# A change to a kernel

A Trainium2 kernel in raw Bass. Each change is traced through the code before it is run; then its result is given, and at the end why.

## The inputs

From the reference program:

~~~python
kernel_name = 'mk_hybrid_d2_jaxref_r8_54c0f6'
~~~

The reference program's inputs, by name, type and shape:

~~~text
L0_attn_a_x: float32 [4, 1024, 128]
L0_attn_a_Wqkv: float32 [128, 384]
L0_attn_a_bqkv: float32 [384]
L0_attn_a_Wo: float32 [128, 128]
L0_attn_a_bo: float32 [128]
L0_attn_b_Wqkv: float32 [128, 384]
L0_attn_b_bqkv: float32 [384]
L0_attn_b_r_sigma: float32 []
L0_attn_b_Wproj: float32 [128, 128]
L0_attn_b_bproj: float32 [128]
L0_ffn_W: float32 [8, 128, 128]
L0_ffn_b: float32 [8, 128]
L0_ffn_logits: float32 [8]
L0_ffn_u: float32 [8]
L1_attn_a_Wq: float32 [128, 128]
L1_attn_a_Wk: float32 [128, 128]
L1_attn_a_Wv: float32 [128, 128]
L1_attn_a_u: float32 [16, 8]
L1_attn_a_v: float32 [16, 8]
L1_attn_a_Wo: float32 [128, 128]
L1_attn_a_bo: float32 [128]
L1_attn_b_Wq: float32 [128, 128]
L1_attn_b_bq: float32 [128]
L1_attn_b_Wk: float32 [128, 128]
L1_attn_b_bk: float32 [128]
L1_attn_b_Wv: float32 [128, 128]
L1_attn_b_bv: float32 [128]
L1_attn_b_Wo: float32 [128, 128]
L1_attn_b_bo: float32 [128]
L1_ffn_weight: float32 [128, 128]
L1_ffn_disha: float32 [64, 128]
~~~

## The kernel

This version passes the check below. Parts that the changes do not touch are left out, as marked.

~~~python
from contextlib import ExitStack
import numpy as np
import concourse.bass as bass
from concourse import mybir
F32 = mybir.dt.float32
BF16 = mybir.dt.bfloat16
U16 = mybir.dt.uint16
ALU = mybir.AluOpType
ACT = mybir.ActivationFunctionType
AX = mybir.AxisListType
B, T, C, H, D = 4, 1024, 128, 16, 8
P = 128
NT = T // P
HALF = 512
TURN = 4
TURNS = H // TURN
STAGES = 4
MASKED, RBF, REL, ROPE = range(STAGES)
EPS = 1e-5
SCALE = float(np.float32(1.0) / np.sqrt(np.float32(D)))
NOPS = 8
BIG = -1e30
BASE = 9 * D
RELROWS = 6 * D
# ... lines 25 to 27 left out
STROWS = [BASE + 3, BASE + 6, BASE + RELROWS + 3, BASE + 3]
REC = BASE + RELROWS
NLOAD = [2, 3, 5, 2]
NMAXD = [1, 0, 3, 1]
def halves(s, qt):
    lo = qt * P if s == MASKED else 0
    return [(h, max(lo, h * HALF), (h + 1) * HALF) for h in range(2) if lo < (h + 1) * HALF]
# ... lines 35 to 42 stand in the diff
    out, n = [], 0
    for x in per_stage:
        out.append(n)
        n += x
    return out
# ... lines 48 to 63 stand in the diff
PL0 = before([B * n for n in POOLOPS])
STORES = [18, 18 + 6, 9 + 9 + 6 + 6, 18]
# ... lines 66 to 68 left out
AHEAD_ST, AHEAD_EXP, AHEAD_PV, AHEAD_MAX, AHEAD_EV, AHEAD_OUT = 16, 2, 4, 2, 1, 16
def loads_before(s, slot):
    return 16 * sum(NLOAD[r] * (NTURN + (slot < 2)) for r in range(s))
def maxes_before(s, slot):
    return 16 * sum(NMAXD[r] * (NTURN + (slot < 1)) for r in range(s))
def build(nc, a, k, out):
# ... lines 75 to 79 left out
    with ctx:
        def sb(name, shape, dt=F32):
            return ctx.enter_context(nc.sbuf_tensor(name, shape, dt))
        def ps(name, shape):
            return ctx.enter_context(nc.psum_tensor(name, shape, F32))
        def sem(name):
            return ctx.enter_context(nc.semaphore(name))
        x = sb("x", [P, B, NT, C])
        kst = [sb(f"kst{i}", [P, TURN, T], BF16) for i in range(2)]
        qst = [sb(f"qst{i}", [P, TURN, T], BF16) for i in range(2)]
# ... lines 90 to 95 stand in the diff
        oT = sb("oT", [P, T])
        den = sb("den", [P, T])
# ... lines 98 to 102 left out
        norms = parts[0:H, 2:4].rearrange("h a p t -> h (a p t)").bitcast(F32).rearrange("h (a t) -> h a t", a=3)
        nparts = proj[0:H, 1:4].rearrange("h a t -> h (a t)").bitcast(BF16).rearrange("h (m i t) -> h m i t", m=2, i=3)
        pool_flag = sb("pool_flag", [1, 2])
        tables = sb("tables", [P, 4, T])
        stats = sb("stats", [P, NT, 6])
# ... lines 108 to 114 stand in the diff
        wq = sb("wq", [P, STAGES, C])
        wqp = sb("wqp", [P, 2, C])
        wk = sb("wk", [P, STAGES, C])
        wkp = sb("wkp", [P, C])
        wv = sb("wv", [P, STAGES, C])
# ... lines 120 to 125 left out
        bv = sb("bv", [P, STAGES, C])
        cols = sb("cols", [P, 16])
        pick = sb("pick", [P, 12, NOPS])
        sig2 = sb("sig2", [P, 2])
        ident = sb("ident", [P, P])
# ... lines 131 to 146 stand in the diff
        s_ldm = [sem(f"s_ldm{i}") for i in range(TURN)]
        s_st = sem("s_st")
        s_exp = sem("s_exp")
        s_pv = sem("s_pv")
        s_ev = sem("s_ev")
        s_os = [sem(f"s_os{i}") for i in range(TURN)]
        s_vs = sem("s_vs")
# ... lines 154 to 163 stand in the diff
        s_xb = sem("s_xb")
        s_ep = sem("s_ep")
        s_ex = sem("s_ex")
        ln = {w: {n: sem(f"s_{w}_{n}") for n in ("stat", "aggr", "eps", "rstd", "xn", "tp", "xt")} for w in "fa"}
        s_fb = sem("s_fb")
        s_fp = sem("s_fp")
        s_fx = sem("s_fx")
        s_pp = sem("s_pp")
        s_pe = sem("s_pe")
        s_va = sem("s_va")
        s_pl = sem("s_pl")
        s_rec = sem("s_rec")
        s_tab = sem("s_tab")
        s_x = sem("s_x")
        s_top = sem("s_top")
        s_dv = sem("s_dv")
        s_ac = sem("s_ac")
        s_held = sem("s_held")
        s_fin = sem("s_fin")
# ... lines 183 to 185 left out
        def hold(eng, q, value):
            eng.wait_ge(q, value)
            if not isinstance(value, int):
                eng.sem_inc(s_held, 1)
        NCONST = [0]
        @block.sync
        def _(sp):
            def const(dst, src):
                sp.dma_start(dst, src).then_inc(s_c, 16)
                NCONST[0] += 16
# ... lines 196 to 223 left out
            const(pick[:, 0], rowb(a["L0_ffn_logits"]))
            const(pick[:, 1], rowb(a["L0_ffn_u"]))
            const(pick[:, 2], rowb(k["rank"]))
            const(wf[:, 1], k["ffn_weight_T"])
            const(wadd[:, :], k["disha_twice"])
# ... lines 229 to 238 stand in the diff
                keys, qs = soft_heads(s)
                r = MAXROW[s]
                for slot in range(TURN):
                    if s == RBF:
                        sp.dma_start(keys[BASE + 3:BASE + 6, slot], k["ones3"].bitcast(BF16)).then_inc(s_kc[s], 16)
                        sp.dma_start(qs[BASE:BASE + 3, slot], k["ones3"].bitcast(BF16)).then_inc(s_kc[s], 16)
                    else:
                        sp.dma_start(keys[r:r + 3, slot], k["minus3"].bitcast(BF16)).then_inc(s_kc[s], 16)
                    if s == REL:
                        sp.dma_start(keys[BASE:REC, slot], k["rel_rows"].bitcast(BF16)).then_inc(s_kc[s], 16)
            def load(s, slot, rec):
                keys, qs = soft_heads(s)
# ... lines 251 to 254 left out
                elif s == REL:
                    pairs = [(keys[0:BASE, slot], records_k[rec, 0:BASE]),
                             (qs[0:REC, slot], records_q[rec, 0:REC]),
                             (qst_up[0:BASE, slot], records_q[rec, 0:BASE]),
                             (qst_up[BASE:REC, slot, 0:T - 1], records_h[rec, :, 1:T]),
                             (qst_zero[0:BASE, slot], records_q[rec, 0:BASE])]
                else:
                    pairs = [(keys[0:BASE, slot], records_k[rec, 0:BASE]), (qs[0:BASE, slot], records_q[rec, 0:BASE])]
# ... lines 263 to 269 stand in the diff
            def store_records(s, b, par):
                done = PL0[s] + b * POOLOPS[s]
                lo = par * H
                def rows(t, r, src):
                    sp.dma_start(t[bass.ds(lo, H), r:r + D], src).then_inc(s_rec, 16)
# ... lines 275 to 283 left out
                if s == RBF:
                    for i in range(3):
                        sp.dma_start(records_k[bass.ds(lo, H), BASE + i], nparts[:, 0, i]).then_inc(s_rec, 16)
                        sp.dma_start(records_q[bass.ds(lo, H), BASE + i], nparts[:, 1, i]).then_inc(s_rec, 16)
            def load_outputs(s, b, kE):
# ... lines 289 to 293 left out
                for g in range(4):
                    q = slice(g * 2 * P, (g + 1) * 2 * P)
                    sp.dma_start(oT[:, q], o[:, 32 * g:32 * g + D]).then_inc(s_eld, 16)
                    sp.dma_start(den[:, q], o[:, 32 * g + D:32 * g + D + 1].to_broadcast([H, D, 2 * P])).then_inc(s_eld, 16)
            const_rows(0)
            for s in range(STAGES):
# ... lines 300 to 302 left out
                if s + 1 < STAGES:
                    if s + 1 >= 2:
                        sp.wait_ge(s_st, W0[s] + AHEAD_ST)
                        for n in range(2):
                            sp.wait_ge(s_ld[n], loads_before(s, n))
                        if SOFT[s - 1]:
                            sp.wait_ge(s_ldm[0], maxes_before(s, 0))
                    const_rows(s + 1)
                for n in range(2):
# ... lines 312 to 318 stand in the diff
                        with sp.If(c == 0):
# ... lines 320 to 335 left out
                    for j in range(TURN):
# ... lines 337 to 343 left out
                        sp.wait_ge(s_st, W0[s] + NT * (TURN * g + j - 1) + AHEAD_ST)
                        load(s, (j + 2) % TURN, (g * TURN + (j + 2)) % (2 * H))
                        if j:
# ... lines 347 to 353 stand in the diff
                load_outputs(STAGES - 1, b, 4 * (STAGES - 1) + b)
            for b in range(B):
                sp.wait_ge(s_fx, 2 * (4 * (STAGES - 1) + b + 1))
                sp.dma_start(out[b].rearrange("(t p) c -> p t c", p=P), x[:, b]).then_inc(s_fin, 16)
            sp.wait_ge(s_fin, 16 * B)
            for n in range(2):
                sp.wait_ge(s_ld[n], loads_before(STAGES, n))
# ... lines 361 to 380 stand in the diff
                                       start=True, stop=not diag)
                        if diag:
                            mm = pe.matmul(bank[:, lo - h * HALF:lo - h * HALF + P], identb[:, :], hide_qk[:, :],
# ... lines 384 to 396 stand in the diff
                kk = keys[0:R, slot, kt * P:(kt + 1) * P]
                buf = pst[:, kt % 2]
                pe.wait_ge(s_exp, w - 1 + AHEAD_EXP)
                nq = queries(s, kt)
                for lo in range(0, nq, HALF):
# ... lines 402 to 423 stand in the diff
                if i == 0:
# ... lines 425 to 430 stand in the diff
                        continue
                    last = max(0, 2 * g) if s == MASKED else 0
# ... lines 433 to 442 stand in the diff
                        pe.wait_ge(ln[w]["xn"], NT * (n + 1))
                    else:
                        pe.wait_ge(ln[w]["xt"], 2 * n + 1)
                    for t in range(4):
                        mm = pe.transpose(pm[:, t * P:(t + 1) * P], xn[:, 4 * h + t], ident[:, :])
                    mm.then_inc(ln[w]["tp"], 1)
                pe.wait_ge(ln[w]["xt"], 2 * n + 2)
            def finish(s, b, kE):
                pe.wait_ge(s_eld, 128 * (kE + 1))
                if SOFT[s]:
                    pe.wait_ge(s_at, 4 * sum(SOFT[:s]) + b + 1)
                for h in range(2):
                    if h:
                        pe.wait_ge(s_ex, 2 * kE + 1)
                    for t in range(4):
                        mm = pe.matmul(pm[:, t * P:(t + 1) * P], oT[:, (4 * h + t) * P:(4 * h + t + 1) * P], wo[:, s],
                                       start=True, stop=True)
                    mm.then_inc(s_ep, 1)
                pe.wait_ge(s_ex, 2 * kE + 2)
                layer_norm("f", kE)
                for h in range(2):
                    if h:
                        pe.wait_ge(s_fx, 2 * kE + 1)
                    for t in range(4):
                        mm = pe.matmul(pm[:, t * P:(t + 1) * P], xnT[:, (4 * h + t) * P:(4 * h + t + 1) * P], wf[:, s // 2],
                                       start=True, stop=True)
                    mm.then_inc(s_fp, 1)
                pe.wait_ge(s_fx, 2 * kE + 2)
            def start(s, b, kP):
# ... lines 472 to 475 left out
                for w in ws:
                    for h in range(2):
                        pe.matmul(pm[:, :], w, xnT[:, h * HALF:(h + 1) * HALF], start=True, stop=True).then_inc(s_pp, 1)
                        n = n + 1
                        pe.wait_ge(s_pe, n)
                for h in range(2):
                    for t in range(4):
                        mm = pe.matmul(pm[:, t * P:(t + 1) * P], xnT[:, (4 * h + t) * P:(4 * h + t + 1) * P], wv[:, s],
                                       start=True, stop=True)
                    mm.then_inc(s_pp, 1)
# ... lines 486 to 496 left out
            pe.wait_ge(s_dv, SETUP_DVE)
# ... lines 498 to 527 stand in the diff
                        with pe.If(b == B - 1):
# ... lines 529 to 538 stand in the diff
                            with pe.If(b == B - 1):
                                start(s + 1, 0, 4 * s + 4)
                        pe.nop()
# ... lines 542 to 548 stand in the diff
                            w = w0 + NT * j + i
                            if SOFT[s]:
# ... lines 551 to 583 stand in the diff
        def _(act):
            def stage_values(slot, par, h, need=None):
                nc.scalar.activation(vst[:, slot, :, 0:D], values[:, par, :, bass.ds(h * D, D)] if not isinstance(h, int)
                                     else values[:, par, :, h * D:(h + 1) * D], ACT.Copy).then_inc(s_vs, 1)
            def take_out(s, g, j):
                act.wait_ge(s_pv, W0[s] + NT * (TURN * g + j + 1) + AHEAD_PV)
                act.wait_ge(s_os[j], 16 * (NTURN * s + g) + AHEAD_OUT)
                nc.scalar.activation(osb[:, j], ppv[:, 0:2 * P], ACT.Copy).then_inc(s_ev, 1)
            def layer_norm(w, n):
                for h in range(2):
                    act.wait_ge(ln[w]["tp"], 2 * n + h + 1)
                    nc.scalar.activation(xnT[:, h * HALF:(h + 1) * HALF], pm[:, :], ACT.Copy).then_inc(ln[w]["xt"], 1)
            def start(s, b, kP, par):
# ... lines 597 to 602 left out
                dst = {0: [[(1, 0)], [(0, 1)]], 1: [[(1, 3)], [(0, 2)]], 2: [[(1, 4), (2, 5)], [(3, 6)], [(0, None)]],
                       3: [[(1, 7)], [(2, 9)], [(0, 8)], [(3, 10)]]}[s]
                for targets in dst:
                    for h in range(2):
                        n = n + 1
                        act.wait_ge(s_pp, n)
                        for slot, col in targets:
                            o = proj[:, slot, h * HALF:(h + 1) * HALF]
                            if col is None:
                                ins = nc.scalar.activation(o, pm[:, :], ACT.Copy)
                            else:
                                ins = nc.scalar.activation(o, pm[:, :], ACT.Identity, bias=cols[:, col:col + 1])
                        ins.then_inc(s_pe, 1)
# ... lines 616 to 620 left out
                if s == RBF:
                    for m in range(2):
                        for h in range(2):
                            n = n + 1
                            act.wait_ge(s_pp, n)
                            nc.scalar.activation(norms[:, m, h * HALF:(h + 1) * HALF], pm[0:H, :], ACT.Copy).then_inc(s_pe, 1)
# ... lines 627 to 629 left out
            nc.scalar.activation(pick[:, 5], pick[:, 4], ACT.Ln, scale=-1.0).then_inc(s_ac, 1)
            act.wait_ge(s_dv, 7)
            nc.scalar.activation(pick[:, 6], pick[:, 3], ACT.Exp).then_inc(s_ac, 1)
# ... lines 633 to 638 left out
            for s in range(STAGES):
                scale = sig2[:, 1:2] if s == RBF else SCALE
                with act.Fori(0, B) as b, act.Fori(0, TURNS) as c:
# ... lines 642 to 656 left out
                    with act.If(c == TURNS - 1):
                        if s + 1 < STAGES:
                            hold(act, s_va, 4 * s + b + 2)
                        else:
                            with act.If(b < B - 1):
                                hold(act, s_va, 4 * s + b + 2)
                        act.nop()
                    w0 = W0[s] + g * NT * TURN
                    nxt = (g + 1) % (2 * TURNS)
# ... lines 666 to 679 stand in the diff
                    take_out(s, g, TURN - 1)
                    stage_values(TURN - 1, nxt // TURNS, (nxt % TURNS) * TURN + (TURN - 1))
            for b in range(1, B):
# ... lines 683 to 732 stand in the diff
                    dve.bn_stats(stats[:, t], xb[:, t]).then_inc(ln[w]["stat"], 1)
                hold(dve, ln[w]["stat"], NT * (n + 1))
# ... lines 735 to 761 left out
            dve.memset(vst[:, :, :, :], 0.0).then_inc(s_dv, 1)
            dve.memset(half_pow[:, :], -0.5).then_inc(s_dv, 1)
            dve.memset(mx[:, :, :], 3.0 * BIG).then_inc(s_dv, 1)
            dve.memset(qst_up[:, :, :], 0.0).then_inc(s_dv, 1)
            dve.memset(qst_zero[:, :, :], 0.0).then_inc(s_dv, 1)
            dve.wait_ge(s_dv, 5)
            dve.memset(vst[:, :, :, D:D + 1], 1.0).then_inc(s_dv, 1)
# ... lines 769 to 772 left out
            dve.tensor_reduce(pick[:, 7, 1:2], pick[:, 0], AX.X, ALU.max).then_inc(s_top, 1)
# ... lines 774 to 776 left out
            dve.tensor_reduce(pick[:, 7, 0:1], pick[:, 6], AX.X, ALU.add).then_inc(s_dv, 1)
# ... lines 778 to 782 left out
            dve.tensor_reduce(pick[:, 10, 0:1], pick[:, 9], AX.X, ALU.max).then_inc(s_dv, 1)
# ... lines 784 to 788 left out
            dve.tensor_reduce(pick[:, 10, 0:1], pick[:, 11], AX.X, ALU.max).then_inc(s_dv, 1)
# ... lines 790 to 794 left out
            for e in range(1, NOPS):
                dve.wait_ge(s_dv, 15 + 2 * e)
                for dst, src in ((wf[:, 0], wcand[:, e]), (bff[:, :], bcand[:, e])):
                    dve.scalar_tensor_tensor(out=dst, in0=src, scalar=pick[:, 11, e:e + 1], in1=dst, op0=ALU.mult,
                                             op1=ALU.add).then_inc(s_dv, 1)
            dve.tensor_tensor(wf[:, 1], wf[:, 1], wadd[:, :], ALU.add).then_inc(s_dv, 1)
            dve.tensor_scalar(sig2[:, 1:2], sig2[:, 0:1], 2.0, None, ALU.mult).then_inc(s_dv, 1)
# ... lines 802 to 815 stand in the diff
                        if s > 0:
# ... lines 817 to 821 left out
                    with dve.If(c == 1):
# ... lines 823 to 826 left out
                        if s + 1 < STAGES:
                            with dve.If(b == B - 1):
                                dve.wait_ge(s_fx, 2 * 4 * s + 2)
                                layer_norm("a", 4 * s + 4, 0)
# ... lines 831 to 851 stand in the diff
        def _(pool):
            def inverse_deviation(w, n):
                hold(pool, ln[w]["aggr"], NT * (n + 1))
# ... lines 855 to 857 left out
            def wide(row):
                return row.unsqueeze(1).to_broadcast([P, NT, C])
            def finish(s, b, kE):
                xb = x[:, b]
                pool.tensor_tensor(xb, xb, wide(bo[:, s]), ALU.add).then_inc(s_xb, 1)
                inverse_deviation("f", kE)
                if s < 2:
                    hold(pool, ln["f"]["xn"], NT * (kE + 1))
                    pool.tensor_tensor(xb, xb, wide(bff[:, :]), ALU.add).then_inc(s_fb, 1)
            def start(s, b, kP, par):
# ... lines 868 to 870 left out
                def step(ins):
                    ins.then_inc(s_pl, 1)
# ... lines 873 to 882 left out
                K, Q, X, Y = (proj[:, i] for i in range(4))
# ... lines 884 to 928 left out
def bf16_bits(v):
    u = np.ascontiguousarray(v, np.float32).view(np.uint32)
    return ((u + 0x7FFF + ((u >> 16) & 1)) >> 16).astype(np.uint16)
def bf16_parts(v):
    out, rest = [], np.array(v, np.float32)
    for _ in range(3):
# ... lines 935 to 938 left out
def shape_constants():
# ... lines 940 to 946 left out
    def every_head(rows):
        return np.tile(rows, (H, 1)).astype(f)
    tables = np.stack([every_head(own_sin[:, :T]), every_head(swap_cos[:, :T]),
# ... lines 950 to 955 stand in the diff
        "tables": tables,
        "rel_rows": np.concatenate([key_parts[p] for p in KPARTS6]),
        "ones3": bf16_bits(np.ones((3, T), f)),
        "minus3": bf16_bits(-np.ones((3, T), f)),
# ... lines 960 to 971 stand in the diff
    w = v.reshape(*v.shape[:-1], -1, 2, D // 2)
# ... lines 973 to 1002 left out
~~~

## The check

Each version is built for the chip and then run in the instruction-level simulator with its race detector on. The run must end, and the outputs must be finite and agree with the reference within bounds. A version can fail by a data race, a semaphore race, a deadlock, NaN or inf, wrong values, a read of memory that it has not written, or a refusal by the build. The simulator fills memory that was never written with NaN and refuses most reads of bytes that still belong to an earlier tile.

## Change 1, to the kernel above

~~~diff
--- before.py
+++ after.py
@@ -35,8 +35,11 @@
 def queries(s, kt):
     return (kt + 1) * P if s == MASKED else T
 FIRST = [(0, qt) for qt in range(8)] + [(1, qt) for qt in range(4)]
-FILL = [sum(len(halves(s, qt)) for _, qt in FIRST) for s in range(STAGES)]
-PERTURN = [TURN * sum(len(halves(s, qt)) for qt in range(8)) for s in range(STAGES)]
+def banks(s, qt):
+    return len(halves(s, qt)) + (s == REL)
+FILL = [sum(banks(s, qt) for _, qt in FIRST) + 1 for s in range(STAGES)]
+PERHEAD = [sum(banks(s, qt) for qt in range(8)) + 1 for s in range(STAGES)]
+PERTURN = [TURN * n for n in PERHEAD]
 SOFT = [s != RBF for s in range(STAGES)]
 NTURN = B * TURNS
 def before(per_stage):
@@ -48,16 +51,10 @@
 S0 = before([(FILL[s] + NTURN * PERTURN[s]) * SOFT[s] for s in range(STAGES)])
 M0 = before([(1 + B * H) * SOFT[s] for s in range(STAGES)])
 W0 = [s * B * H * NT for s in range(STAGES)]
-def copies(qt):
-    return 3 if qt == 3 else 2
 def ahead(j, i):
     return ((j + 1) % TURN, 4 + i) if i < 4 else ((j + 2) % TURN, i - 4)
-CPFILL = sum(copies(qt) for _, qt in FIRST)
-CP_QK, CP_KQ, CPTURN = {}, {}, 0
-for _j in range(TURN):
-    for _i in range(NT):
-        CP_QK[_j, _i] = CPTURN = CPTURN + copies(ahead(_j, _i)[1])
-        CP_KQ[_j, _i] = CPTURN = CPTURN + 2
+TO_MAX = [sum(banks(s, ahead(0, i)[1]) for i in range(6)) + 1 for s in range(STAGES)]
+FIRST_TO_MAX = [sum(banks(s, qt) for qt in range(8)) + 1 for s in range(STAGES)]
 GROUPS = [6, 10, 8, 10]
 G0 = before([B * n for n in GROUPS])
 POOLOPS = [8 + 1, 8 + 1 + 2 + 8, 16 + 6, 8 + 6 + 1]
@@ -90,6 +87,7 @@
         qst_up = sb("qst_up", [P, TURN, T], BF16)
         qst_zero = sb("qst_zero", [P, TURN, T], BF16)
         probs = sb("probs", [P, 4, T])
+        probs_x = sb("probs_x", [P, 4, 2 * P])
         vst = sb("vst", [P, TURN, NT, 32])
         values = sb("values", [P, 2, NT, C])
         osb = sb("osb", [P, TURN, 2 * P])
@@ -108,7 +106,7 @@
         meanvar = sb("meanvar", [P, NT, 2])
         rstd = sb("rstd", [P, 2, NT])
         half_pow = sb("half_pow", [P, NT])
-        mx = sb("mx", [P, TURN, 2 * NT])
+        mx = sb("mx", [P, TURN, 3 * NT])
         mfull = sb("mfull", [P, 3, NT])
         mparts = sb("mparts", [P, 3, NT], BF16)
         mrow = sb("mrow", [3 * NT, P], BF16)
@@ -131,16 +129,16 @@
         identb = sb("identb", [P, P], BF16)
         hide_qk = sb("hide_qk", [P, P], BF16)
         hide_kq = sb("hide_kq", [P, P], BF16)
-        up_qk = sb("up_qk", [P, P], U16)
-        zero_qk = sb("zero_qk", [P, P + 1], U16)
-        up_kq = sb("up_kq", [P, P], U16)
-        zero_kq = sb("zero_kq", [P, P], U16)
+        low_qk = sb("low_qk", [P, P + 1], BF16)
+        low_kq = sb("low_kq", [P, P + 1], BF16)
+        up_qk = sb("up_qk", [P, P], BF16)
+        up_kq = sb("up_kq", [P, P], BF16)
+        off_diag = sb("off_diag", [P, P], BF16)
         neghalf = sb("neghalf", [P, H])
         pst = ps("pst", [P, 2, T])
         pmax = ps("pmax", [P, 2, HALF])
         ppv = ps("ppv", [P, HALF])
         pm = ps("pm", [P, HALF])
-        pmb = pm[:, :].bitcast(BF16)
         s_c = sem("s_c")
         s_kc = [sem(f"s_kc{i}") for i in range(STAGES)]
         s_ld = [sem(f"s_ld{i}") for i in range(TURN)]
@@ -154,10 +152,6 @@
         s_s = sem("s_s")
         s_sm = sem("s_sm")
         s_mc = sem("s_mc")
-        s_mt = sem("s_mt")
-        s_mr = sem("s_mr")
-        s_dg = sem("s_dg")
-        s_cp = sem("s_cp")
         s_eld = sem("s_eld")
         s_rc = sem("s_rc")
         s_at = sem("s_at")
@@ -229,10 +223,9 @@
             const(sig2[:, 0:1], a["L0_attn_b_r_sigma"].to_broadcast([P, 1]))
             const(ident[:, :], k["ident"])
             const(neghalf[:, :], k["neghalf"])
-            for dst, n in ((identb, "ident_bf"), (hide_qk, "hide_qk"), (hide_kq, "hide_kq")):
+            for dst, n in ((identb, "ident_bf"), (hide_qk, "hide_qk"), (hide_kq, "hide_kq"), (low_qk, "low_qk"),
+                           (low_kq, "low_kq"), (up_qk, "up_qk"), (up_kq, "up_kq"), (off_diag, "off_diag")):
                 const(dst[:, :], k[n].bitcast(BF16))
-            for dst, n in ((up_qk, "up_qk"), (zero_qk, "zero_qk"), (up_kq, "up_kq"), (zero_kq, "ident_int")):
-                const(dst[:, :], k[n])
             for n in range(4):
                 const(tables[:, n], k["tables"][n])
             def const_rows(s):
@@ -263,7 +256,7 @@
                 for dst, src in pairs:
                     sp.dma_start(dst, src).then_inc(s_ld[slot], 16)
             def place_max(s, slot, count):
-                sp.wait_ge(s_mr, count)
+                sp.wait_ge(s_sm, count + AHEAD_MAX)
                 r = MAXROW[s]
                 for dst in ([qst[s % 2]] if s != REL else [qst[0], qst_up, qst_zero]):
                     sp.dma_start(dst[r:r + 3, slot], mrow[:, :]).then_inc(s_ldm[slot], 16)
@@ -312,7 +305,7 @@
                     sp.wait_ge(s_st, W0[s] + AHEAD_ST)
                     load(s, n, n)
                 if SOFT[s]:
-                    place_max(s, 0, M0[s] + 1)
+                    place_max(s, 0, S0[s] + FIRST_TO_MAX[s])
                 with sp.Fori(0, B) as b, sp.Fori(0, TURNS) as c:
                     g = b * TURNS + c
                     if s > 0:
@@ -347,7 +340,7 @@
                             sp.wait_ge(s_ev, B * H * s + TURN * g + j + AHEAD_EV)
                             sp.dma_start(heads_out[g * TURN + (j - 1)], osb[:, j - 1]).then_inc(s_os[j - 1], 16)
                         if SOFT[s]:
-                            place_max(s, (j + 1) % TURN, M0[s] + TURN * g + j + 2)
+                            place_max(s, (j + 1) % TURN, S0[s] + FILL[s] + g * PERTURN[s] + (j * PERHEAD[s] + TO_MAX[s]))
                     sp.wait_ge(s_ev, B * H * s + TURN * g + TURN + AHEAD_EV)
                     sp.dma_start(heads_out[g * TURN + (TURN - 1)], osb[:, TURN - 1]).then_inc(s_os[TURN - 1], 16)
             for b in range(1, B):
@@ -361,20 +354,23 @@
             sp.wait_ge(s_ldm[0], maxes_before(STAGES, 0))
         @block.tensor
         def _(pe):
-            def scores_qk(s, slot, qt, v, n):
+            def scores_qk(s, slot, qt, v, n, odd):
                 keys, qs = soft_heads(s)
                 R = SROWS[s]
                 q = slice(qt * P, (qt + 1) * P)
                 for h, lo, hi in halves(s, qt):
                     pe.wait_ge(s_sm, v + (n + 1))
-                    bank = pmax[:, n % 2]
+                    bank = pmax[:, (n + odd) % 2]
                     if s == REL:
                         cut = min(max((qt + 1) * P, lo), hi)
-                        segs = [(qst[0], lo, cut), (qst_up, cut, hi)]
-                        for qq, p0, p1 in segs:
+                        m0, m1 = max(qt * P, lo), min((qt + 1) * P + 1, hi)
+                        for qq, p0, p1 in ((qst[0], lo, cut), (qst_up, cut, hi)):
                             if p1 > p0:
                                 mm = pe.matmul(bank[:, p0 - h * HALF:p1 - h * HALF], qq[0:R, slot, q],
-                                               keys[0:R, slot, p0:p1], start=True, stop=True)
+                                               keys[0:R, slot, p0:p1], start=p0 == lo, stop=p1 == hi and m1 <= m0)
+                        if m1 > m0:
+                            mm = pe.matmul(bank[:, m0 - h * HALF:m1 - h * HALF], identb[:, :],
+                                           low_qk[:, m0 - qt * P:m1 - qt * P], start=False, stop=True)
                     else:
                         diag = s == MASKED and lo == qt * P
                         mm = pe.matmul(bank[:, lo - h * HALF:hi - h * HALF], qs[0:R, slot, q], keys[0:R, slot, lo:hi],
@@ -384,13 +380,17 @@
                                            start=False, stop=True)
                     mm.then_inc(s_s, 1)
                     n += 1
+                if s == REL:
+                    pe.wait_ge(s_sm, v + (n + 1))
+                    bank = pmax[:, (n + odd) % 2]
+                    m = P if qt < NT - 1 else P - 1
+                    pe.matmul(bank[:, 0:P], qst_up[0:R, slot, q], keys[0:R, slot, q], start=True, stop=False)
+                    pe.matmul(bank[:, 0:P], identb[:, :], up_qk[:, :], start=False, stop=False)
+                    pe.matmul(bank[:, P:P + m], qs[0:BASE, slot, q], keys[0:BASE, slot, qt * P + 1:qt * P + 1 + m],
+                              start=False, stop=False)
+                    pe.matmul(bank[:, P:P + m], identb[:, :], off_diag[:, 0:m], start=False, stop=True).then_inc(s_s, 1)
+                    n += 1
                 return n
-            def diag_qk(slot, qt):
-                q = slice(qt * P, (qt + 1) * P)
-                n = P + 1 if qt < NT - 1 else P
-                pe.matmul(pm[:, 0:P], qst_up[0:REC, slot, q], kst[0][0:REC, slot, q], start=True, stop=True)
-                pe.matmul(pm[:, P:P + n], qst[0][0:BASE, slot, q], kst[0][0:BASE, slot, qt * P:qt * P + n],
-                          start=True, stop=True).then_inc(s_dg, 1)
             def scores_kq(s, slot, kt, w):
                 keys, qs = soft_heads(s)
                 R = STROWS[s]
@@ -402,22 +402,29 @@
                     hi = min(lo + HALF, nq)
                     if s == REL:
                         cut = min(max(kt * P, lo), hi)
+                        first = kt * P - 1
+                        m0, m1 = max(first, lo), min((kt + 1) * P, hi)
                         for qq, p0, p1 in ((qst_up, lo, cut), (qst[0], cut, hi)):
                             if p1 > p0:
-                                mm = pe.matmul(buf[:, p0:p1], kk, qq[0:R, slot, p0:p1], start=True, stop=True)
+                                mm = pe.matmul(buf[:, p0:p1], kk, qq[0:R, slot, p0:p1], start=p0 == lo,
+                                               stop=p1 == hi and m1 <= m0)
+                        if m1 > m0:
+                            mm = pe.matmul(buf[:, m0:m1], identb[:, :], low_kq[:, m0 - first:m1 - first],
+                                           start=False, stop=True)
                     else:
                         diag = s == MASKED and hi == nq
                         mm = pe.matmul(buf[:, lo:hi], kk, qs[0:R, slot, lo:hi], start=True, stop=not diag)
                         if diag:
                             mm = pe.matmul(buf[:, nq - P:nq], identb[:, :], hide_kq[:, :], start=False, stop=True)
+                if s == REL:
+                    pe.wait_ge(s_exp, w + AHEAD_EXP)
+                    c = 1 if kt == 0 else 0
+                    alt = pm[:, 2 * P:4 * P]
+                    pe.matmul(alt[:, c:P], kk, qst_zero[0:R, slot, kt * P - 1 + c:(kt + 1) * P - 1], start=True, stop=False)
+                    pe.matmul(alt[:, c:P], identb[:, :], off_diag[:, c:P], start=False, stop=False)
+                    pe.matmul(alt[:, P:2 * P], kk, qst_up[0:R, slot, kt * P:(kt + 1) * P], start=False, stop=False)
+                    mm = pe.matmul(alt[:, P:2 * P], identb[:, :], up_kq[:, :], start=False, stop=True)
                 mm.then_inc(s_st, 1)
-            def diag_kq(slot, kt):
-                R = STROWS[REL]
-                kk = kst[0][0:R, slot, kt * P:(kt + 1) * P]
-                c = 1 if kt == 0 else 0
-                pe.matmul(pm[:, 0:P], kk, qst_up[0:R, slot, kt * P:(kt + 1) * P], start=True, stop=True)
-                pe.matmul(pm[:, P + c:2 * P], kk, qst_zero[0:R, slot, kt * P - 1 + c:(kt + 1) * P - 1],
-                          start=True, stop=True).then_inc(s_dg, 1)
             def pv(s, j, i, w, N):
                 kt = NT - 1 - i
                 pe.wait_ge(s_exp, w + 1 + AHEAD_EXP)
@@ -425,6 +432,15 @@
                     pe.wait_ge(s_ev, N + AHEAD_EV)
                     pe.wait_ge(s_vs, N + 1)
                 nq = queries(s, kt)
+                def alternatives():
+                    first = kt * P
+                    spans = [(first, P, 2 * P), (first, 1, P)] + ([(first - 1, 0, 1)] if kt else [])
+                    for q, c0, c1 in spans:
+                        g, at = q // (2 * P), q % (2 * P)
+                        pe.matmul(ppv[32 * g:32 * g + 32, at:at + c1 - c0], vst[:, j, kt, :], probs_x[:, i % 4, c0:c1],
+                                  start=False, stop=False, tile_position=(0, 32 * g))
+                if s == REL and i > 0:
+                    alternatives()
                 for g in range(4):
                     n = min(2 * P, nq - g * 2 * P)
                     if n <= 0:
@@ -433,10 +449,15 @@
                     mm = pe.matmul(ppv[32 * g:32 * g + 32, 0:n], vst[:, j, kt, :],
                                    probs[:, i % 4, g * 2 * P:g * 2 * P + n],
                                    start=(i == 0), stop=(kt == last), tile_position=(0, 32 * g))
+                if s == REL and i == 0:
+                    alternatives()
                 mm.then_inc(s_pv, 1)
-            def turn_max(s, count):
-                pe.wait_ge(s_mc, 5 * count)
-                pe.transpose(pmb[0:3 * NT, 0:P], mparts[:, :, :].rearrange("p a t -> p (a t)"), identb[:, :]).then_inc(s_mt, 1)
+            def turn_max(count, v, n, odd):
+                pe.wait_ge(s_mc, 6 * count)
+                pe.wait_ge(s_sm, v + (n + 1))
+                pe.transpose(pmax[:, (n + odd) % 2].bitcast(BF16)[0:3 * NT, 0:P], mparts[:, :, :].rearrange("p a t -> p (a t)"),
+                             identb[:, :]).then_inc(s_s, 1)
+                return n + 1
             def layer_norm(w, n):
                 for h in range(2):
                     if h == 0:
@@ -498,30 +519,17 @@
             start(0, 0, 0)
             for s in range(STAGES):
                 pe.wait_ge(s_kc[s], KC[s])
-                v = cp = 0
+                v = 0
                 if SOFT[s]:
                     for n, qt in FIRST:
                         if qt == 0:
                             pe.wait_ge(s_ld[n], loads_before(s, n) + 16 * NLOAD[s])
-                        v = scores_qk(s, n, qt, S0[s], v)
-                        if s == REL:
-                            if cp:
-                                pe.wait_ge(s_cp, cp)
-                            if n == 1 and qt == 0:
-                                pe.wait_ge(s_mr, M0[s] + 1)
-                            diag_qk(n, qt)
-                            cp += copies(qt)
+                        v = scores_qk(s, n, qt, S0[s], v, S0[s] % 2)
                         if n == 0 and qt == 7:
-                            if s == REL:
-                                pe.wait_ge(s_cp, cp)
-                            turn_max(s, M0[s] + 1)
+                            v = turn_max(M0[s] + 1, S0[s], v, S0[s] % 2)
                 with pe.Fori(0, B) as b, pe.Fori(0, TURNS) as c:
                     g = b * TURNS + c
                     with pe.If(c == 0):
-                        if SOFT[s]:
-                            pe.wait_ge(s_mr, M0[s] + TURN * g + 1)
-                        if s == REL:
-                            pe.wait_ge(s_cp, CPFILL + CPTURN * g)
                         if s > 0:
                             with pe.If(b < B - 1):
                                 finish(s - 1, (b + 1) % B, 4 * s + b - 3)
@@ -529,10 +537,6 @@
                             finish(s, 0, 4 * s)
                         pe.nop()
                     with pe.If(c == 1):
-                        if SOFT[s]:
-                            pe.wait_ge(s_mr, M0[s] + TURN * g + 1)
-                        if s == REL:
-                            pe.wait_ge(s_cp, CPFILL + CPTURN * g)
                         with pe.If(b < B - 1):
                             start(s, (b + 1) % B, 4 * s + b + 1)
                         if s + 1 < STAGES:
@@ -542,7 +546,6 @@
                     v0 = S0[s] + FILL[s] + g * PERTURN[s]
                     v = 0
                     w0 = W0[s] + g * NT * TURN
-                    cp0 = CPFILL + g * CPTURN
                     for j in range(TURN):
                         n = TURN * g + j
                         for i in range(NT):
@@ -551,33 +554,20 @@
                                 slot, qt = ahead(j, i)
                                 if i == 4:
                                     pe.wait_ge(s_ld[slot], loads_before(s, slot) + 16 * NLOAD[s] * (g + (j + 2) // TURN + 1))
-                                v = scores_qk(s, slot, qt, v0, v)
-                                if s == REL:
-                                    pe.wait_ge(s_cp, cp0 + (CP_QK[j, i] - copies(qt)))
-                                    if i == 6:
-                                        pe.wait_ge(s_mr, M0[s] + n + 2)
-                                    diag_qk(slot, qt)
+                                v = scores_qk(s, slot, qt, v0, v, (S0[s] + FILL[s]) % 2)
                             if i == 0:
                                 if SOFT[s]:
                                     pe.wait_ge(s_ldm[j], maxes_before(s, j) + 16 * NMAXD[s] * (g + 1))
                                 else:
                                     pe.wait_ge(s_ld[j], loads_before(s, j) + 16 * NLOAD[s] * (g + 1))
                             scores_kq(s, j, NT - 1 - i, w)
-                            if s == REL:
-                                pe.wait_ge(s_cp, cp0 + CP_QK[j, i])
-                                diag_kq(j, NT - 1 - i)
                             if SOFT[s] and i == 5:
-                                if s == REL:
-                                    pe.wait_ge(s_cp, cp0 + CP_KQ[j, i])
-                                else:
-                                    pe.wait_ge(s_mr, M0[s] + n + 1)
-                                turn_max(s, M0[s] + n + 2)
+                                v = turn_max(M0[s] + n + 2, v0, v, (S0[s] + FILL[s]) % 2)
                             if NT * j + i >= 2:
                                 jj, ii = divmod(NT * j + i - 2, NT)
                                 pv(s, jj, ii, w - 2, B * H * s + TURN * g + jj)
                     for ii in (NT - 2, NT - 1):
                         pv(s, TURN - 1, ii, w0 + NT * (TURN - 1) + ii, B * H * s + TURN * g + TURN - 1)
-            pe.wait_ge(s_mr, M0[-1] + 1 + B * H)
             for b in range(1, B):
                 finish(STAGES - 1, b, 4 * (STAGES - 1) + b)
         @block.scalar
@@ -666,14 +656,16 @@
                     for j in range(TURN):
                         for i in range(NT):
                             w = w0 + NT * j + i
-                            if s == REL:
-                                act.wait_ge(s_cp, CPFILL + g * CPTURN + CP_KQ[j, i])
-                            else:
-                                act.wait_ge(s_st, w + 1 + AHEAD_ST)
+                            act.wait_ge(s_st, w + 1 + AHEAD_ST)
                             act.wait_ge(s_pv, w - 3 + AHEAD_PV)
                             nq = queries(s, NT - 1 - i)
-                            nc.scalar.activation(probs[:, i % 4, 0:nq], pst[:, (NT - 1 - i) % 2, 0:nq], ACT.Exp,
-                                                 scale=scale).then_inc(s_exp, 1)
+                            ins = nc.scalar.activation(probs[:, i % 4, 0:nq], pst[:, (NT - 1 - i) % 2, 0:nq], ACT.Exp,
+                                                       scale=scale)
+                            if s == REL:
+                                alt = slice(1 if i == NT - 1 else 0, 2 * P)
+                                ins = nc.scalar.activation(probs_x[:, i % 4, alt], pm[:, 2 * P:4 * P][:, alt], ACT.Exp,
+                                                           scale=scale)
+                            ins.then_inc(s_exp, 1)
                             if j and i == 1:
                                 take_out(s, g, j - 1)
                                 stage_values(j - 1, nxt // TURNS, (nxt % TURNS) * TURN + (j - 1))
@@ -683,50 +675,40 @@
                 layer_norm("f", 4 * (STAGES - 1) + b)
         @block.vector
         def _(dve):
-            def reduce_qk(s, slot, qt, v, n, cp, dg):
-                if s == REL:
-                    h = qt // 4
-                    at = qt * P - h * HALF
-                    to = P + 1 if qt % 4 < 3 else P
-                    spans = [(pmax[:, h, at:at + P], up_qk[:, :], pm[:, 0:P]),
-                             (pmax[:, h, at:at + to], zero_qk[:, 0:to], pm[:, P:P + to])]
-                    if qt == 3:
-                        spans.append((pmax[:, 1, 0:1], zero_qk[:, P:P + 1], pm[:, 2 * P:2 * P + 1]))
-                    hold(dve, s_dg, dg + 1)
-                    for m, (dst, mask, src) in enumerate(spans):
-                        dve.copy_predicated(dst, mask, src).then_inc(s_cp, 1)
-                        hold(dve, s_cp, cp + (m + 1))
+            def reduce_qk(s, slot, qt, v, n, odd):
                 for h, lo, hi in halves(s, qt):
                     dve.wait_ge(s_s, v + (n + 1))
-                    dve.tensor_reduce(mx[:, slot, h * NT + qt:h * NT + qt + 1], pmax[:, n % 2, lo - h * HALF:hi - h * HALF],
+                    dve.tensor_reduce(mx[:, slot, h * NT + qt:h * NT + qt + 1], pmax[:, (n + odd) % 2, lo - h * HALF:hi - h * HALF],
+                                      AX.X, ALU.max).then_inc(s_sm, 1)
+                    n += 1
+                if s == REL:
+                    m = P if qt < NT - 1 else P - 1
+                    dve.wait_ge(s_s, v + (n + 1))
+                    dve.tensor_reduce(mx[:, slot, 2 * NT + qt:2 * NT + qt + 1], pmax[:, (n + odd) % 2, 0:P + m],
                                       AX.X, ALU.max).then_inc(s_sm, 1)
                     n += 1
                 return n
-            def split_max(slot, count, v):
-                n = 5 * (count - 1)
+            def split_max(s, slot, count, v):
+                n = 6 * (count - 1)
+                third = 2 * NT if s == REL else 0
                 dve.wait_ge(s_sm, v + AHEAD_MAX)
-                dve.tensor_tensor(mfull[:, 0], mx[:, slot, 0:NT], mx[:, slot, NT:2 * NT], ALU.max).then_inc(s_mc, 1)
+                dve.tensor_tensor(mfull[:, 2], mx[:, slot, 0:NT], mx[:, slot, NT:2 * NT], ALU.max).then_inc(s_mc, 1)
                 dve.wait_ge(s_mc, n + 1)
+                dve.tensor_tensor(mfull[:, 0], mfull[:, 2], mx[:, slot, third:third + NT], ALU.max).then_inc(s_mc, 1)
+                dve.wait_ge(s_mc, n + 2)
                 dve.tensor_copy(mparts[:, 0], mfull[:, 0]).then_inc(s_mc, 1)
-                dve.wait_ge(s_mc, n + 2)
+                dve.wait_ge(s_mc, n + 3)
                 dve.tensor_tensor(mfull[:, 1], mfull[:, 0], mparts[:, 0], ALU.subtract).then_inc(s_mc, 1)
-                dve.wait_ge(s_mc, n + 3)
+                dve.wait_ge(s_mc, n + 4)
                 dve.tensor_copy(mparts[:, 1], mfull[:, 1]).then_inc(s_mc, 1)
-                dve.wait_ge(s_mc, n + 4)
+                dve.wait_ge(s_mc, n + 5)
                 dve.tensor_tensor(mparts[:, 2], mfull[:, 1], mparts[:, 1], ALU.subtract).then_inc(s_mc, 1)
-            def copy_max(s, count, slot, landed):
-                dve.wait_ge(s_mt, count)
+            def copy_max(slot, landed, v, n, odd):
+                dve.wait_ge(s_s, v + (n + 1))
                 if landed is not None:
                     dve.wait_ge(s_ldm[slot], landed)
-                dve.tensor_copy(mrow[:, :], pmb[0:3 * NT, 0:P]).then_inc(s_mr, 1)
-            def patch_kq(kt, cp, dg):
-                buf = pst[:, kt % 2]
-                c = 1 if kt == 0 else 0
-                hold(dve, s_dg, dg + 1)
-                dve.copy_predicated(buf[:, kt * P:(kt + 1) * P], up_kq[:, :], pm[:, 0:P]).then_inc(s_cp, 1)
-                hold(dve, s_cp, cp + 1)
-                dve.copy_predicated(buf[:, kt * P - 1 + c:(kt + 1) * P - 1], zero_kq[:, c:P], pm[:, P + c:2 * P])\
-                    .then_inc(s_cp, 1)
+                dve.tensor_copy(mrow[:, :], pmax[:, (n + odd) % 2].bitcast(BF16)[0:3 * NT, 0:P]).then_inc(s_sm, 1)
+                return n + 1
             def layer_norm(w, n, b):
                 xb = x[:, b]
                 for t in range(NT):
@@ -802,14 +784,13 @@
             dve.wait_ge(s_x, 16 * B)
             layer_norm("a", 0, 0)
             for s in range(STAGES):
-                v = cp = 0
+                v = 0
                 if SOFT[s]:
-                    for m, (n, qt) in enumerate(FIRST):
-                        v = reduce_qk(s, n, qt, S0[s], v, cp, m)
-                        cp += copies(qt)
+                    for n, qt in FIRST:
+                        v = reduce_qk(s, n, qt, S0[s], v, S0[s] % 2)
                         if n == 0 and qt == 7:
-                            split_max(0, M0[s] + 1, S0[s] + v)
-                            copy_max(s, M0[s] + 1, 0, maxes_before(s, 0) or None)
+                            split_max(s, 0, M0[s] + 1, S0[s] + v)
+                            v = copy_max(0, maxes_before(s, 0) or None, S0[s], v, S0[s] % 2)
                 with dve.Fori(0, B) as b, dve.Fori(0, TURNS) as c:
                     g = b * TURNS + c
                     with dve.If(c == 0):
@@ -831,21 +812,17 @@
                         dve.nop()
                     v0 = S0[s] + FILL[s] + g * PERTURN[s]
                     v = 0
-                    cp0 = CPFILL + g * CPTURN
-                    dg0 = len(FIRST) + 2 * NT * TURN * g
                     for j in range(TURN):
                         n = TURN * g + j
                         for i in range(NT):
                             if not SOFT[s]:
                                 continue
                             slot, qt = ahead(j, i)
-                            v = reduce_qk(s, slot, qt, v0, v, cp0 + (CP_QK[j, i] - copies(qt)), dg0 + 2 * (NT * j + i))
+                            v = reduce_qk(s, slot, qt, v0, v, (S0[s] + FILL[s]) % 2)
                             if i == 3:
-                                split_max(slot, M0[s] + n + 2, v0 + v)
-                            if s == REL:
-                                patch_kq(NT - 1 - i, cp0 + CP_QK[j, i], dg0 + (2 * (NT * j + i) + 1))
+                                split_max(s, slot, M0[s] + n + 2, v0 + v)
                             if i == 5:
-                                copy_max(s, M0[s] + n + 2, j, maxes_before(s, j) + 16 * NMAXD[s] * (g + 1))
+                                v = copy_max(j, maxes_before(s, j) + 16 * NMAXD[s] * (g + 1), v0, v, (S0[s] + FILL[s]) % 2)
             for b in range(1, B):
                 finish(STAGES - 1, b, 4 * (STAGES - 1) + b)
         @block.gpsimd
@@ -950,6 +927,8 @@
                        every_head(own_sin[:, T:]), every_head(swap_cos[:, T:]),
                        every_head(np.concatenate([cos, cos])[:, :T]), every_head(np.concatenate([-sin, sin])[:, :T])])
     key_parts = bf16_parts(np.concatenate([cos[:, :T], sin[:, :T]]).astype(f))
+    def hide(where):
+        return bf16_bits(np.where(where, f(BIG), f(0)))
     i = np.arange(P)
     wide = np.arange(P + 1)
     return {
@@ -960,12 +939,13 @@
         "rank": np.arange(NOPS, 0, -1).astype(f),
         "ident": np.eye(P, dtype=f),
         "ident_bf": bf16_bits(np.eye(P, dtype=f)),
-        "ident_int": np.eye(P, dtype=np.uint16),
-        "hide_qk": bf16_bits(np.where(i[None, :] < i[:, None], f(BIG), f(0))),
-        "hide_kq": bf16_bits(np.where(i[:, None] < i[None, :], f(BIG), f(0))),
-        "up_qk": (i[None, :] >= i[:, None] + 2).astype(np.uint16),
-        "zero_qk": (wide[None, :] == i[:, None] + 1).astype(np.uint16),
-        "up_kq": (i[:, None] >= i[None, :] + 2).astype(np.uint16),
+        "hide_qk": hide(i[None, :] < i[:, None]),
+        "hide_kq": hide(i[:, None] < i[None, :]),
+        "low_qk": hide((wide[None, :] > i[:, None]) & ((wide[None, :] < P) | (i[:, None] == P - 1))),
+        "low_kq": hide((wide[None, :] - 1 < i[:, None]) & ((wide[None, :] > 0) | (i[:, None] == 0))),
+        "up_qk": hide(i[None, :] < i[:, None] + 2),
+        "up_kq": hide(i[:, None] < i[None, :] + 2),
+        "off_diag": hide(i[None, :] != i[:, None]),
         "neghalf": np.where(i[:, None] // D == np.arange(H)[None, :], f(-0.5), f(0)).astype(f),
     }
 def swap_halves(v):
~~~

### Trace

1. Hunks, in order.
   - `banks`, `FILL`, `PERHEAD`, `PERTURN`: the numbering of `s_s`/`s_sm` changes. `TO_MAX` and `FIRST_TO_MAX` are new; the `copies`/`CP_*` tables go.
   - SBUF: `probs_x` is added, `mx` grows to 3*NT, and the U16 masks become five BF16 additive masks. `pmb`, `s_mt`, `s_mr`, `s_dg`, `s_cp` go.
   - SP: mask constants change, and `place_max` waits on `s_sm`.
   - PE: `scores_qk` adds masks and an extra `pmax` bank. `scores_kq` adds masks and `pm[:, 256:512]`. `pv` adds `alternatives`. `turn_max` transposes into `pmax`. Both diag functions and their waits go.
   - ACT: a second Exp goes into `probs_x`.
   - DVE: a third reduce, a six-step `split_max`, `copy_max` from `pmax`, and no patches.
   - Host: masks are built by `hide`.

2. Counts. MASKED has two halves for qt 0..3 and one for 4..7, so FILL = 20+1 = 21, PERHEAD = 13, PERTURN = 52. REL: 37, 25, 100. ROPE: 25, 17, 68. S0 = 0, 853, 853, 2490. Could bank parity slip? Fill uses `S0[s] % 2` and the loop uses `(S0[s] + FILL[s]) % 2`, and PERTURN is even, so the bank is always the absolute item number mod 2. Stage 0 ends at 21+832 = 853, which is S0[2]. PE and DVE add one at the same places: after qt 7 of head 0, and after i = 5. PE runs `scores_kq` between, which makes no `s_s` item. The parity closes.

3. Bank reuse. PE waits `s_sm >= v + (n + 1)` with an offset of 2, so item n-2 has been consumed. The transpose obeys the same wait and `copy_max` raises `s_sm` only after reading. No PE write meets a DVE read in one bank, the collision that the Trainium skill's PSUM page warns of.

4. `place_max` counts. Fill of stage 0: 12 reduces, then copy is item 13, and `FIRST_TO_MAX[0]` = 13. Loop, MASKED, j=0: qt 4,5,6,7,0,1 gives 4+4 = 8, plus the copy = 9 = `TO_MAX[0]`. For j=3 it is 3*13+9 = 48, and two more qt of two banks reach 52. REL: 6*3+1 = 19, with 3*25+19 = 94, then 6 more give 100. The wait therefore means that `mrow` has been written.

5. Can `copy_max` holding a `pmax` bank deadlock PE? In the loop it waits for `s_ldm[j]` at (g+1) placements. PE waited for exactly that at i = 0 before reaching i = 5. The placement for slot j came from head n-1's item (or fill), already issued. At stage fill, `maxes_before(s, 0)` is 17 placements, the last of which depends on the previous stage's last head, whose PE work precedes the fill. No cycle.

6. `split_max`. `mfull[:, 2]` is written, then `s_mc >= n+1`, then `mfull[:, 0]`, and each dependent operation waits for its producer up to n+5. PE waits 6*count. Next count's writes to `mparts` follow `copy_max`, which waited for the transpose. For other stages `third = 0` reads the first part again. The memset covers `mx[:, :, :]`. The RAW hazard of the Vector page is met by the waits.

7. Masks, QK. Output row i, column k. `low_qk` hides k > i inside the block, and column P only for i = 127, where k = i+1. For qt=3, h=0: m0=384, m1=512. For h=1: m0=512, m1=513, `low_qk[:, 128:129]`. For qt=7, h=1: m0=896, m1=1024. The extra bank keeps k >= i+2 through `up_qk`, and k = i+1 through `off_diag`, with m=127 for qt=7. The reduce reads 0:P+m, all written.

8. Masks, KQ. kt=4: lo=0 gives m0=511, m1=512, `low_kq[:, 0:1]`. lo=512 gives 512..640, `low_kq[:, 1:129]`. kt=0: m0=0, `low_kq[:, 1:129]`. kt=3, lo=512: m0=m1=512, none. In `pm`, the zero part has q = kt*P-1+col, and `off_diag` keeps k = q+1. `up_kq` keeps k >= q+2. Every pair is counted once.

9. Start flags. Is some second segment added to stale data? `start=p0 == lo` on the first segment clears the written bits of the whole bank on every quadrant written (Trainium skill, PSUM page), and the next segment overwrites clear bits. With cut == lo the first segment is absent and the second has p0 == lo. In `pm` and the extra bank the second half has `start=False` after a clearing start. These close. The bf16 transpose leaves bits clear, and the next item there starts with True.

10. `pm` ownership. `scores_kq` waits `s_exp >= w + 2`, so exps up to w-1, both activations of each, are finished. The waits on Exp w-1 itself are for kq w-1 and pv w-5, both issued earlier. At a turn's end `pv` waits for the last exp, so `finish` and `start` may write `pm` without the removed `s_mr`/`s_cp` waits, which guarded the old transpose and patches. The tail of `start` is left out. Its readers had to be done before the old transpose into `pm` too, which no `s_mr` wait supplied.

11. ACT. Only the second Exp increments `s_exp`. ScalarE is a strict FIFO, and `start` already puts the increment on the last of several activations. At kt=0 `alt` starts at 1, the first column PE wrote.

12. `pv`. Spans for kt=3: (384, 128..256), (384, 1..128), (383, 0..1). The groups are g=1 at 128, 128, 127. Widths fit 256. kt=0 has two spans, so `probs_x` column 0 is not read. For i=0, `mm` is the last main matmul, while `alternatives()` comes after it. Does `s_pv` fire too early? ACT rewrites `probs_x[:, 0]` at w+4, and also waits for `s_st` of kq w+4. That matmul is issued after pv w (pv w follows kq w+2), and matmuls complete in program order by the TensorE page. `take_out` waits for i=7. The gap closes. For i=0 the main matmuls start every quadrant first; for i>0 alternatives accumulate on set bits.

13. Circle through `s_ev`. pv(i=0) of head j, issued at i=2, needs `take_out(j-1)`. That follows exp i=1 and needs the last pv of head j-1, issued at i=1. kq at i=2 waits exp i=1 only. No circle.

14. Operands. The bf16 transpose goes into a bf16 view of a PSUM bank, as before. Matmuls of one column and 129 columns are within a bank. PSUM is 4+2+1+1 = 8 banks. SBUF grows by about 4.5 KB; the visible tiles with estimates for omitted ones come near 204 KB of about 212,800 bytes, and an exact total cannot be formed.

15. Constants: `NCONST` counts the eight bf16 loads itself. All masks are finite at -1e30, so Exp yields 0.

16. Nothing failed. The riskiest access is ACT's rewrite of `probs_x[:, 0]` after an early `s_pv`, closed by `act.wait_ge(s_st, w + 1 + AHEAD_ST)`. Remaining doubt lies in the SBUF total and omitted lines. The forecast is a pass.

Verdict before the run: it passes the check (chance of passing: 77 in 100).

### Result

The version passed the check.

## Why change 1 passed

A near version failed with a data race:

~~~text
PsumBankConflict: PSUM bank conflict (core 0): Activation READ(pm) and the earlier PE WRITE(pm) both use PSUM bank 7, partitions 0-31, and nothing orders them: the earlier instruction is PE instruction #7564 and engine Activation is only synchronized with PE instructions through #7563.
Prior Instruction I-3734 :  PE Matmult wait:S[s_mc]>=R[PE_tmp_3731] out=[dt.bfloat16@pm_set:[[1024, 24], [1, 128]]] in=[dt.bfloat16@identb_set:[[128, 128], [1, 128]], dt.bfloat16@mparts_set:[[24, 128], [1, 24]]] start_tensor_calc=True stop_tensor_calc=True is_transpose=True tile_size=(128, 32) tile_position=(0, 0)  update:S[s_mt]++1
[cut]
~~~

From that version to this one (the hunks that bear on the fault; 15 others are left out):

~~~diff
--- before.py
+++ after.py
@@ -38,6 +38,7 @@
 def banks(s, qt):
     return len(halves(s, qt)) + (s == REL)
-FILL = [sum(banks(s, qt) for _, qt in FIRST) for s in range(STAGES)]
-PERTURN = [TURN * sum(banks(s, qt) for qt in range(8)) for s in range(STAGES)]
+FILL = [sum(banks(s, qt) for _, qt in FIRST) + 1 for s in range(STAGES)]
+PERHEAD = [sum(banks(s, qt) for qt in range(8)) + 1 for s in range(STAGES)]
+PERTURN = [TURN * n for n in PERHEAD]
 SOFT = [s != RBF for s in range(STAGES)]
 NTURN = B * TURNS
@@ -137,5 +140,4 @@
         ppv = ps("ppv", [P, HALF])
         pm = ps("pm", [P, HALF])
-        pmb = pm[:, :].bitcast(BF16)
         s_c = sem("s_c")
         s_kc = [sem(f"s_kc{i}") for i in range(STAGES)]
@@ -361,5 +361,5 @@
                 for h, lo, hi in halves(s, qt):
                     pe.wait_ge(s_sm, v + (n + 1))
-                    bank = pmax[:, n % 2]
+                    bank = pmax[:, (n + odd) % 2]
                     if s == REL:
                         cut = min(max((qt + 1) * P, lo), hi)
@@ -453,7 +453,10 @@
                     alternatives()
                 mm.then_inc(s_pv, 1)
-            def turn_max(s, count):
+            def turn_max(count, v, n, odd):
                 pe.wait_ge(s_mc, 6 * count)
-                pe.transpose(pmb[0:3 * NT, 0:P], mparts[:, :, :].rearrange("p a t -> p (a t)"), identb[:, :]).then_inc(s_mt, 1)
+                pe.wait_ge(s_sm, v + (n + 1))
+                pe.transpose(pmax[:, (n + odd) % 2].bitcast(BF16)[0:3 * NT, 0:P], mparts[:, :, :].rearrange("p a t -> p (a t)"),
+                             identb[:, :]).then_inc(s_s, 1)
+                return n + 1
             def layer_norm(w, n):
                 for h in range(2):
@@ -564,6 +563,5 @@
                             scores_kq(s, j, NT - 1 - i, w)
                             if SOFT[s] and i == 5:
-                                pe.wait_ge(s_mr, M0[s] + n + 1)
-                                turn_max(s, M0[s] + n + 2)
+                                v = turn_max(M0[s] + n + 2, v0, v, (S0[s] + FILL[s]) % 2)
                             if NT * j + i >= 2:
                                 jj, ii = divmod(NT * j + i - 2, NT)
@@ -707,9 +704,10 @@
                 dve.wait_ge(s_mc, n + 5)
                 dve.tensor_tensor(mparts[:, 2], mfull[:, 1], mparts[:, 1], ALU.subtract).then_inc(s_mc, 1)
-            def copy_max(s, count, slot, landed):
-                dve.wait_ge(s_mt, count)
+            def copy_max(slot, landed, v, n, odd):
+                dve.wait_ge(s_s, v + (n + 1))
                 if landed is not None:
                     dve.wait_ge(s_ldm[slot], landed)
-                dve.tensor_copy(mrow[:, :], pmb[0:3 * NT, 0:P]).then_inc(s_mr, 1)
+                dve.tensor_copy(mrow[:, :], pmax[:, (n + odd) % 2].bitcast(BF16)[0:3 * NT, 0:P]).then_inc(s_sm, 1)
+                return n + 1
             def layer_norm(w, n, b):
                 xb = x[:, b]
@@ -821,9 +819,9 @@
                                 continue
                             slot, qt = ahead(j, i)
-                            v = reduce_qk(s, slot, qt, v0, v)
+                            v = reduce_qk(s, slot, qt, v0, v, (S0[s] + FILL[s]) % 2)
                             if i == 3:
                                 split_max(s, slot, M0[s] + n + 2, v0 + v)
                             if i == 5:
-                                copy_max(s, M0[s] + n + 2, j, maxes_before(s, j) + 16 * NMAXD[s] * (g + 1))
+                                v = copy_max(j, maxes_before(s, j) + 16 * NMAXD[s] * (g + 1), v0, v, (S0[s] + FILL[s]) % 2)
             for b in range(1, B):
                 finish(STAGES - 1, b, 4 * (STAGES - 1) + b)
~~~

The riskiest place is PSUM bank 7, `pm`. In REL, `scores_kq` writes `pm[:, 2 * P:4 * P]`, its last matmul raises `s_st`, and ACT then reads that range with its second Exp. Within `scores_kq`, PE touches `pm` again only after `pe.wait_ge(s_exp, w + AHEAD_EXP)`.

The near version's `turn_max` put its transpose into `pmb[0:3 * NT, 0:P]`, the same bank, at `i == 5`, directly after `scores_kq`. The message shows that order: ACT is synchronized through PE #7563, and the transpose is #7564, a write of 24 partitions with `update:S[s_mt]`. The ACT instruction is not named. It is likely the Exp into `probs_x`, the REL read of `pm` that follows `s_st`. The byte ranges are disjoint. The deciding rule, in the message and on the PSUM page, goes by bank and quadrant.

Here the transpose goes to `pmax[:, (n + odd) % 2]`, which ACT does not read in the printed code. It is an ordinary item of the ring: PE first waits `pe.wait_ge(s_sm, v + (n + 1))`, DVE waits on `s_s`, and `copy_max` raises `s_sm` after its read. `PERTURN` is a multiple of four, so bank parity holds across turns: 52, 100 and 68 for the soft stages.

On a chip. No chip run of this version is shown, and a pass in the simulator leaves that open.

The trace in hindsight. Step 3 decided it, by putting the transpose in the `s_s`/`s_sm` ring, and step 10 closed `pm` against both Exp activations. Neither set the old transpose beside ACT's new read of `pm`, which is why the move was needed.

Step 5 is false where it says "`maxes_before(s, 0)` is 17 placements". That holds for REL only; for ROPE it is 34, 17 of MASKED and 17 of REL, a value of 1088. The last of REL's 17 depends on MASKED's last head, not on the previous stage's, since RBF places none. The conclusion stands.

Step 14's "near 204 KB" rested on estimates for left-out tiles, and step 10 left the tail of `start` open. The pass settles that the build found room and that the checker saw no conflict there.

To carry over. When a second engine starts to read part of a PSUM bank, list every access to that bank by the other engines, reads included, however disjoint its columns. Check that each one not already covered by the producing matmul's signal is ordered against that reader, or goes to another bank or quadrant.
